# A change to a kernel

A Trainium2 kernel in raw Bass. Each change is traced through the code before it is run; then its result is given, and at the end why.

## The inputs

The reference program's inputs, by name, type and shape:

~~~text
L0_attn_x: float32 [4, 1024, 128]
L0_attn_Wq: float32 [128, 128]
L0_attn_Wk: float32 [128, 128]
L0_attn_Wv: float32 [128, 128]
L0_attn_Wo: float32 [128, 128]
L0_attn_W_down_kv: float32 [128, 32]
L0_attn_W_up_k: float32 [32, 128]
L0_attn_W_up_v: float32 [32, 128]
L0_ffn_w_router: float32 [128, 8]
L0_ffn_fc1_w: float32 [8, 128, 256]
L0_ffn_fc2_w: float32 [8, 128, 128]
L0_ffn_gate_w: float32 [128, 256]
L0_ffn_up_w: float32 [128, 256]
L0_ffn_down_w: float32 [256, 128]
~~~

## The kernel

This version passes the check below. Parts that the changes do not touch are left out, as marked.

~~~python
from contextlib import ExitStack
import numpy as np
import concourse.bass as bass
from concourse import mybir
F32 = mybir.dt.float32
F32R = mybir.dt.float32r
BF16 = mybir.dt.bfloat16
I32 = mybir.dt.int32
U32 = mybir.dt.uint32
ALU = mybir.AluOpType
ACT = mybir.ActivationFunctionType
AX_X = mybir.AxisListType.X
P = 128
HEADS = 16
HD = 8
CLAMP = 10000.0
DECAY_RATE = 0.01 * 0.01
EPS = 1e-5
# ... lines 19 to 25 stand in the diff
    pos = np.arange(S, dtype=np.float64) - S // 2
    rows = np.stack([np.exp(-DECAY_RATE * pos), np.exp(DECAY_RATE * pos)]).astype(np.float32)
    j, i = np.arange(P)[:, None].astype(np.float64), np.arange(P)[None, :].astype(np.float64)
    diag = np.exp(-2 * DECAY_RATE * np.maximum(j - i, 0.0))
# ... lines 30 to 32 left out
    rows_of = [np.tril(np.ones((8, 8)), -1), np.tril(np.ones((GROUP, GROUP)), -1), P * np.arange(GROUP * 4), np.arange(BLOCKS)]
# ... lines 34 to 38 left out
def block_kernel(nc, x, Wq, Wk, Wv, Wo, Wd, Wuk, Wuv, Wr, fc1, fc2, gate_w, up_w, down_w,
                 decay_rows, const_pack, decay_band, out):
    B, S, D = x.shape
    L = Wd.shape[1]
    E, _, F2 = fc1.shape
    F = F2 // 2
    NT = S // P
    HALF = S // 2
    CT = HALF // P
    NCH = B * 2
    QUADS = HEADS // 4
    NQ = NCH * QUADS
    TPC = QUADS * NT
    TILES = NCH * TPC
    NE = E + gate_w.shape[1] // F
    UB = 4
    UNITS = BLOCKS // UB
# ... lines 56 to 59 left out
    for c0, c1, b0, b1 in GROUPS:
# ... lines 61 to 64 left out
    sorted_dram = nc.dram_tensor("sorted_dram", (BLOCKS * P, D), F32, kind="Internal").ap()
    result_dram = nc.dram_tensor("result_dram", (BLOCKS * P, D), F32, kind="Internal").ap()
    expert_dram = nc.dram_tensor("expert_dram", (E, P, 3 * F), F32, kind="Internal").ap()
    raw_dram = nc.dram_tensor("raw_dram", (2, P, S), F32, kind="Internal").ap()
    with ExitStack() as ctx:
        def sb(name, shape, dt=F32):
            return ctx.enter_context(nc.sbuf_tensor(name, shape, dt))
        def sem(name):
            return ctx.enter_context(nc.semaphore(name))
# ... lines 74 to 76 left out
        V = sb("V", [P, 2, NT, HEADS, HD + 1])
# ... lines 78 to 80 left out
        pool_f = sb("pool_f", [P, 2, HALF])
        rows_sb = sb("rows_sb", [P, 2, S])
# ... lines 83 to 104 left out
        testv = sb("testv", [P, 6 * NCH])
        flag = sb("flag", [1, 1], I32)
        small = sb("small", [P, 832])
        onehot = sb("onehot", [P, 2, NCH, CT, E])
        counts = sb("counts", [P, GROUP, CT + 1, E])
        chosen = sb("chosen", [P, CT + 1, E])
        slots = sb("slots", [P, 2, GROUP * CT], U32)
        block_e = sb("block_e", [P, BLOCKS], I32)
        room = sb("room", [P, BLOCKS * E])
# ... lines 114 to 117 left out
        before = cpk[:, 2 * P + 64:3 * P + 64]
# ... lines 119 to 122 left out
            at[0] += n
            return cpk[:, at[0] - n:at[0]]
        before_e, before_c, steps, block_no = const_row(E * E), const_row(GROUP * GROUP), const_row(GROUP * 4), const_row(BLOCKS)
        late = stage[:, :, :, :, :, :].rearrange("p a n m v s -> p (a n m v s)").bitcast(F32)
# ... lines 127 to 134 stand in the diff
        acc = [buf[:, n, :] for buf in (x_tok, xT) for n in range(2)] + [qk[:, n, m, :] for n in range(2) for m in range(2)]
        y_blk = pflat[:, 2 * HALF:4 * HALF].rearrange("p (u s) -> p u s", u=2)
        silu = pflat[:, 4 * HALF:7 * HALF].rearrange("p (u s) -> p u s", u=3)
        hid = pflat[:, 7 * HALF:11 * HALF].rearrange("p (u s) -> p u s", u=4)
# ... lines 139 to 141 left out
        g_qk = kflat[0:HD, 0:4 * S].rearrange("d (k h s) -> d k h s", k=2, h=2)
# ... lines 143 to 146 left out
        g_stat = test[:, 4:8]
        g_part, g_acc, g_out = y_blk[:, 0, :], y_blk[:, 1, :], xT_blk[:, 0, :]
        ps = ctx.enter_context(nc.psum_tensor("ps", [P, 8, HALF], F32))
        bank = [ps[:, n, :] for n in range(8)]
        SLOTS, OUT_BANK, SIDE_BANK, BANKS = 3, 6, 7, 8
        s_pack, s_rows, s_wkv, s_wq, s_wo, s_experts = (sem(n) for n in (
            "pack_loaded", "rows_loaded", "wkv_loaded", "wq_loaded", "wo_wr_loaded", "experts_loaded"))
        experts_joined, rows_cleared, rows_sent = sem("experts_joined"), sem("rows_cleared"), sem("rows_sent")
        x_loaded = [sem("x_loaded0"), sem("x_loaded1")]
        res_loaded = [sem("res_loaded0"), sem("res_loaded1")]
        wkv_added, fold_done, fold_copied = sem("wkv_added"), sem("fold_done"), sem("fold_copied")
        first_turned, first_ready, first_kept, first_v_kept = (sem(n) for n in ("first_turned", "first_ready", "first_kept", "first_v_kept"))
        consts_done = sem("consts_done")
        dve_chain, pool_chain = sem("dve_chain"), sem("pool_chain")
        split_by_dve, split_by_pool = sem("split_by_dve"), sem("split_by_pool")
        squared = sem("squared")
        parts_stored = [sem("parts_stored0"), sem("parts_stored1")]
        first_stored = sem("first_stored")
        stack_loaded = [sem("stack_loaded0"), sem("stack_loaded1")]
        scores_ready, diag_done, exp_done, pv_done, o_evacuated = (sem(n) for n in (
            "scores_ready", "diag_done", "exp_done", "pv_done", "o_evacuated"))
# ... lines 168 to 175 stand in the diff
        var_ready, xn_ready = sem("var_ready"), sem("xn_ready")
        gap_ready, gexp_ready = sem("gap_ready"), sem("gexp_ready")
        var2_ready, rstd2_ready, out_ready = sem("var2_ready"), sem("rstd2_ready"), sem("out_ready")
        stored = sem("stored")
        test_ready = sem("test_ready")
        fast_over = sem("fast_over")
        g_x_in, g_band_in, g_raw_out, g_loaded, g_res_in, g_stored = (sem(n) for n in (
            "g_x_in", "g_band_in", "g_raw_out", "g_loaded", "g_res_in", "g_stored"))
        g_pe, g_dve, g_act, g_chain = sem("g_pe"), sem("g_dve"), sem("g_act"), sem("g_chain")
        gp_pe, gp_dve, g_pairs = sem("gp_pe"), sem("gp_dve"), sem("g_pairs_begun")
        gf_pe, gf_dve, gf_act, gf_pool = sem("gf_pe"), sem("gf_dve"), sem("gf_act"), sem("gf_pool")
# ... lines 187 to 190 left out
        for n in range(2 * TILES):
            c, kt = n // 2 // TPC, n // 2 % NT
            crossings.append(crossings[-1] + crossing(c, kt))
        def side_places(c):
            d, p = c - 1, c + 2
            z = 0 if c % 2 else 4
            places = {("xT", p): (0 if c % 2 else 2,), ("o", 4 * d + 3): (z + (1 if c % 2 else 0),),
                      ("q", p): (z + 2, z + 3) if c % 2 else (z + 1, z + 2), ("a", d): (6 if c % 2 else 7,),
                      ("k", p): (z + 8, z + 9), ("wo", d): (z + 10, z + 11), ("o", 4 * c): (z + 13,),
                      ("x", d): (z + 16,), ("norm", p): (z + 17,), ("lg", d): (z + 18, z + 19), ("o", 4 * c + 1): (z + 21,),
                      ("cnt", d): (z + 24,), ("v", p): (z + 25, z + 26), ("o", 4 * c + 2): (z + 27,)}
            if c == 0:
                places.update({("norm", 0): (14,), ("norm", 1): (15,)})
            if c == NCH - 2:
                places["flag", 0] = (12,)
            gone = [n for n in places if n[0] in ("xT", "q", "k", "v") and p >= NCH or n[0] == "norm" and n[1] >= NCH
                    or n[0] in ("a", "wo", "x", "lg", "cnt") and d < 0 or n[0] == "cnt" and d >= GROUP or n[0] == "o" and n[1] < 0]
            for n in gone:
                del places[n]
            return dict(sorted(places.items(), key=lambda item: item[1]))
        def side_names(c):
            return list(side_places(c))
        numbers = {}
        for c in range(NCH):
            for name in side_names(c):
# ... lines 216 to 234 stand in the diff
            if k + 1 < len(work) and work[k + 1][0] == "unit":
                names += [("T",) + work[k + 1]]
            if k < len(work):
                w = work[k]
                for i in range(2 if w[0] == "shared" else 1):
                    names += [("p",) + w + (i,), ("g",) + w + (i,)]
            if k:
                names += [("dn",) + work[k - 1]]
            if k in LAST_STEPS:
                names += [("last", LAST_STEPS[k])]
            return names
        by_engine = {"dve": 0, "act": 0}
        for k in range(len(work) + 1):
            for name in ring_names(k):
                eng = "act" if name[0] in ("T", "p") or name[:2] == ("dn", "unit") else "dve"
                by_engine[eng] += 1
# ... lines 251 to 260 stand in the diff
        pair_no = {w: i for i, w in enumerate(pairs)}
        def pair_user(i):
            return ("dn",) + pairs[i][:-1]
        at = [0]
# ... lines 265 to 273 left out
        weights = [small_tile(CT * 8, 1) for _ in range(NCH - GROUP)]
        stats2 = [small_tile(CT * 6, 1) for _ in range(2)]
        mv2 = [small_tile(CT * 2, 1) for _ in range(NCH)]
        var2, rstd2, shift2, w1, w2 = ([small_tile(CT) for _ in range(NCH)] for _ in range(5))
        assert at[0] <= small.shape[1], at[0]
# ... lines 279 to 283 left out
        def tok(t):
            return slice(t * P, (t + 1) * P)
# ... lines 286 to 289 left out
        def _(sp):
            def load_x(p):
                sp.dma_start(by_tile(x_tok[:, p % 2, :]), x_half[p]).then_inc(x_loaded[p % 2], 16)
            def load_res(d):
                if d >= 2:
                    sp.wait_ge(side_kept, numbers["wo", d - 2])
# ... lines 296 to 310 left out
            for v in range(2):
                sp.dma_start(rows_sb[:, v, :], decay_rows[v:v + 1, :].to_broadcast([P, S])).then_inc(s_rows, 16)
            sp.wait_ge(split_by_pool, 1)
# ... lines 314 to 326 left out
            sp.wait_ge(split_by_pool, 2)
            store_parts(0, 1, parts_stored[1])
            sp.dma_start(expert_dram[:, :, 0:2 * F], fc1).then_inc(experts_joined, 16)
            sp.dma_start(expert_dram[:, :, 2 * F:3 * F], fc2).then_inc(experts_joined, 16)
# ... lines 331 to 336 stand in the diff
                    sp.wait_ge(scores_ready, 2 * NT * (Q + 1))
                    n = (Q + 2) // QUADS
                    if (Q + 2) % QUADS == 0:
                        if n == 1:
# ... lines 341 to 346 left out
                    load_res(c)
                if g == 1 and c + 2 < NCH:
                    for n in range(2):
                        sp.wait_ge(split_by_pool, 2 * c + 3 + n)
# ... lines 351 to 357 stand in the diff
                    sp.dma_start(dn_sb[:, 0:E, :], fc2.rearrange("e i h -> i e h")).then_inc(s_experts, 16)
# ... lines 359 to 392 stand in the diff
            for i, c in enumerate(FINISH_ORDER):
                sp.wait_ge(out_ready, i + 1)
                sp.dma_start(out_half[c], by_tile(acc[c])).then_inc(stored, 16)
            sp.wait_ge(stored, 16 * NCH)
            sp.sem_inc(fast_over, 1)
            sp.wait_ge(side_kept, numbers["flag", 0])
            fits = sp.value_load(flag[0:1, 0:1], min_val=0, max_val=P)
            with sp.If(fits < P):
                sp.dma_start(g_band, decay_band).then_inc(g_band_in, 16)
                for b in range(B):
                    if b:
                        sp.wait_ge(gp_dve, 5 * b)
                    for h in range(2):
                        sp.dma_start(by_tile(g_x[:, h * HALF:(h + 1) * HALF]), x_half[2 * b + h]).then_inc(g_x_in, 16)
# ... lines 407 to 410 left out
                    with sp.Fori(0, HEADS // 2) as p:
                        sp.wait_ge(g_chain, p * (16 * 9) + (b * 8 * 16 * 9 + 1))
                        for n in range(2):
                            sp.dma_start(g_qk[:, n, :, :],
                                         raw_dram[n, bass.ds(p * 2 * HD, 2 * HD), :].rearrange("(h d) s -> d h s", h=2)).then_inc(g_loaded, 16)
# ... lines 416 to 422 left out
                sp.wait_ge(g_stored, 16 * NCH)
        @block.gpsimd
        def _(pool):
# ... lines 426 to 433 left out
            def split(n, p, v):
# ... lines 435 to 439 left out
                rest(nc.gpsimd.tensor_tensor(lo, pool_f[:, v, :], hi.bitcast(F32), ALU.subtract))
            def split_end():
                pool.wait_ge(pool_chain, links[0])
                pool.sem_inc(split_by_pool, 1)
# ... lines 444 to 446 left out
            def squares_of(p):
                if p:
                    pool.wait_ge(side_kept, numbers["norm", p - 1])
# ... lines 450 to 457 left out
            def ln2_power(c):
                i = FINISH_ORDER.index(c)
                pool.wait_ge(var2_ready, i + 1)
                link(nc.gpsimd.tensor_tensor(rstd2[c], var2[c], mhalf, ALU.pow))
                nc.gpsimd.tensor_tensor(shift2[c], mv2[c][:, :, 0], rstd2[c], ALU.mult).then_inc(rstd2_ready, 1)
# ... lines 463 to 471 stand in the diff
            def fetch(c):
                rows = [b1 * P for c0, c1, b0, b1 in GROUPS if c0 <= c < c1][0]
                if c >= 2:
                    pool.wait_ge(combined, c - 1)
                for s in range(2):
                    for t in range(CT):
                        pool.wait_ge(ring_ready, fetch_after(c, s * CT + t))
                        pool.indirect_dma_start(out=gathered[:, c % 2, s, tok(t)], out_offset=None, in_=result_dram[0:rows, :],
                                                in_offset=bass.IndirectOffsetOnAxis(ap=slots[:, s, c * CT + t:c * CT + t + 1], axis=0),
                                                bounds_check=rows - 1, oob_is_err=False).then_inc(results_gathered[c % 2], 16)
# ... lines 482 to 490 left out
            split(0, 1, 1)
            split_end()
            squares_of(0)
            squares_of(1)
# ... lines 495 to 507 stand in the diff
                        pool.wait_ge(first_stored, 3 * PARTS)
                    if p == 3:
                        pool.wait_ge(parts_stored[1], PARTS)
                    elif p >= 4:
# ... lines 512 to 515 left out
                    pool.wait_ge(side_kept, numbers["k", p])
                    squares_of(p)
                if d >= 0:
                    ln1_rows(d)
                if p < NCH:
                    split(1, p, 0)
                    split(1, p, 1)
# ... lines 523 to 560 stand in the diff
                pool.wait_ge(fast_over, 1)
                for d in range(NCH):
                    pool.wait_ge(gf_dve, 28 * d + 2)
                    nc.gpsimd.tensor_tensor(rstd, var, mhalf, ALU.pow).then_inc(gf_pool, 1)
# ... lines 565 to 569 left out
        def _(act):
# ... lines 571 to 592 left out
            def exponential(n):
                m, j, s = n // 2, n % 2, n % SLOTS
                if m >= 3 and j == 0:
                    act.wait_ge(pv_done, m - 2)
                if crossing(m // TPC, m % NT):
                    act.wait_ge(diag_done, crossings[n + 1])
                else:
                    act.wait_ge(scores_ready, n + 1)
                nc.scalar.activation(probs[:, m % 3, 2 * j:2 * j + 2, :], ps[:, 2 * s:2 * s + 2, :], ACT.Exp, scale=SCALE).then_inc(exp_done, 1)
# ... lines 602 to 609 left out
            act.wait_ge(pv_done, TILES)
            rows_done = 0
            for name in ring_order:
# ... lines 613 to 618 left out
                act.wait_ge(ring_ready, number)
                if name[0] == "T":
                    nc.scalar.activation(xT_blk[:, name[2] % 2, :], ring_bank(name), ACT.Copy).then_inc(ring_by_act, 1)
                elif name[0] == "p":
                    i = pair_no[name[1:]]
                    if i >= 3:
                        act.wait_ge(ring_by_dve, ring[("g",) + pairs[i - 3]][2])
                    nc.scalar.activation(silu[:, i % 3, :], ring_bank(name), ACT.Silu).then_inc(ring_by_act, 1)
                else:
                    u = name[2]
                    if u >= 2:
                        act.wait_ge(results_stored[u % 2], 16 * (u // 2))
# ... lines 631 to 633 left out
            act.wait_ge(side_kept, numbers["flag", 0])
# ... lines 635 to 647 left out
        def _(pe):
            mm = nc.tensor.matmul
            def turn(dst, src):
                for t in range(CT):
                    last = nc.tensor.transpose(dst[:, tok(t)], src[:, tok(t)], ident)
                return last
# ... lines 654 to 657 left out
            turn(bank[0], x_tok[:, 0, :]).then_inc(first_turned, 1)
            pe.wait_ge(fold_copied, 1)
            mm(bank[3][0:L, 0:P], Wd_sb[:, :], wfold[:, 0, :], start=True, stop=True).then_inc(fold_done, 1)
            pe.wait_ge(x_loaded[1], 16)
            turn(bank[1], x_tok[:, 1, :]).then_inc(first_turned, 1)
            pe.wait_ge(fold_copied, 2)
            for n in range(2):
                mm(bank[4 + n][:, 0:P], wfold[0:L, 1, :], Wu_sb[:, n, :], start=True, stop=True).then_inc(fold_done, 1)
            pe.wait_ge(fold_copied, 4)
            pe.wait_ge(first_kept, 1)
            mm(bank[2], wfold[:, 2, :], xT[:, 0, :], start=True, stop=True).then_inc(first_ready, 1)
            pe.wait_ge(s_wq, 16)
            mm(bank[3], Wq_sb[:, :], xT[:, 0, :], start=True, stop=True).then_inc(first_ready, 1)
            pe.wait_ge(first_kept, 2)
            mm(bank[4], wfold[:, 2, :], xT[:, 1, :], start=True, stop=True).then_inc(first_ready, 1)
            mm(bank[5], Wq_sb[:, :], xT[:, 1, :], start=True, stop=True).then_inc(first_ready, 1)
# ... lines 674 to 678 left out
            def scores(n):
# ... lines 680 to 684 left out
                if n >= SLOTS:
                    pe.wait_ge(exp_done, n - SLOTS + 1)
# ... lines 687 to 694 left out
                last.then_inc(scores_ready, 1)
            def outputs(m):
# ... lines 697 to 701 left out
                pe.wait_ge(exp_done, 2 * m + 2)
# ... lines 703 to 705 left out
                last.then_inc(pv_done, 1)
            count = [0]
            def side(name):
                count[0] += 1
                assert numbers[name] == count[0], name
                if count[0] > 1:
                    pe.wait_ge(side_kept, count[0] - 1)
                return bank[SIDE_BANK]
            def turn_x(p):
                dst = side(("xT", p))
                pe.wait_ge(x_loaded[p % 2], 16 * (p // 2 + 1))
                turn(dst, x_tok[:, p % 2, :]).then_inc(side_ready, 1)
# ... lines 718 to 754 left out
            def test_sum():
                dst = side(("flag", 0))
                pe.wait_ge(test_ready, 1)
                mm(dst[0:1, 0:1], test[:, 2:3], ones, start=True, stop=True).then_inc(side_ready, 1)
            def beside(c, t):
                for name, at_tiles in side_places(c).items():
# ... lines 761 to 771 left out
                    elif what == "a":
                        turn(side(name), a_tok[:, k % 2, :]).then_inc(side_ready, 1)
# ... lines 774 to 780 left out
                    elif what == "x":
                        dst = side(name)
                        pe.wait_ge(xn_ready, k + 1)
                        turn(dst, xn[:, k, :]).then_inc(side_ready, 1)
# ... lines 785 to 798 left out
            for m in range(TILES + 1):
                if m + 1 < TILES:
# ... lines 801 to 804 left out
                if m < TILES:
                    beside(m // TPC, m % TPC)
            assert count[0] == SIDE_TOTAL
            ring_count = [0]
            def place(name):
                ring_count[0] += 1
                assert ring[name][0] == ring_count[0], name
                n = ring_count[0] % BANKS
                if ring_count[0] <= BANKS:
                    if n == OUT_BANK:
                        pe.wait_ge(o_evacuated, NQ)
                    elif n == SIDE_BANK:
                        pe.wait_ge(side_kept, SIDE_TOTAL)
                    else:
                        pe.wait_ge(exp_done, 2 * TILES)
                else:
                    number, eng, k = ring[ring_order[ring_count[0] - 1 - BANKS]]
                    pe.wait_ge(ring_by_act if eng == "act" else ring_by_dve, k)
# ... lines 823 to 838 stand in the diff
                        pe.wait_ge(ring_by_dve, ring["last", "x"][2])
                    last = mm(dst, up_sb[:, e, k * F:(k + 1) * F], xnT[:, c, :], start=True, stop=True)
                last.then_inc(ring_ready, 1)
            def down(w):
                dst = place(("dn",) + w)
                hids = [hid[:, i % 4, :] for i, pair in enumerate(pairs) if pair[:-1] == w]
# ... lines 845 to 851 stand in the diff
                        mm(dst[:, tok(t)], hids[0][:, tok(t)], dn_sb[:, E, :], start=True, stop=False)
                        last = mm(dst[:, tok(t)], hids[1][:, tok(t)], dn_sb[:, E + 1, :], start=False, stop=True)
                last.then_inc(ring_ready, 1)
            def last_step(k):
                what = LAST_STEPS[k]
# ... lines 857 to 859 left out
                elif what == "a":
                    pe.wait_ge(ring_by_dve, ring["last", "o"][2])
                    last = turn(dst, a_tok[:, LAST % 2, :])
                elif what == "wo":
                    pe.wait_ge(ring_by_dve, ring["last", "a"][2])
                    last = out_project(dst)
                elif what == "x":
                    pe.wait_ge(xn_ready, NCH)
                    last = turn(dst, xn[:, LAST, :])
                else:
                    pe.wait_ge(ring_by_dve, ring["last", "x"][2])
                    last = route(dst, LAST)
                last.then_inc(ring_ready, 1)
            pe.wait_ge(s_experts, 5 * 16)
            for k in range(len(work) + 1):
# ... lines 875 to 885 left out
            pe.wait_ge(side_kept, numbers["flag", 0])
            fits = pe.value_load(flag[0:1, 0:1], min_val=0, max_val=P)
            with pe.If(fits < P):
                pe.wait_ge(fast_over, 1)
                for b in range(B):
# ... lines 891 to 922 left out
                    for h in range(2):
                        d = 2 * b + h
                        pe.wait_ge(g_chain, (b + 1) * HEADS * NT * 9 + 1)
                        turn(bank[6], g_a[:, h * HALF:(h + 1) * HALF]).then_inc(gf_pe, 1)
# ... lines 927 to 929 left out
                        turn(bank[6], xn[:, 0, :]).then_inc(gf_pe, 1)
# ... lines 931 to 944 left out
        def _(dve):
# ... lines 946 to 970 left out
            nc.vector.memset(V[:, :, :, :, HD:HD + 1], 1.0).then_inc(first_v_kept, 1)
# ... lines 972 to 991 left out
            def keep(name, dst):
                copy(dst, taken(name)).then_inc(side_kept, 1)
# ... lines 994 to 1048 left out
            def order_counts(c0, c1):
                n = c1 - c0
                totals, off = counts[:, c0:c1, CT, :], chunk_off_all[:, c0:c1, :]
                r = room[:, 0:n * E * n].rearrange("p (c e k) -> p c e k", c=n, e=E)
                earlier = before_c.rearrange("p (c k) -> p c k", c=GROUP)[:, c0:c1, c0:c1]
                link(tt(r, totals.rearrange("p k e -> p e k").unsqueeze(1).to_broadcast([P, n, E, n]),
                        earlier.unsqueeze(2).to_broadcast([P, n, E, n]), ALU.mult))
                link(reduce(off, r, AX_X, ALU.add))
                link(tt(total, off[:, n - 1, :], totals[:, n - 1, :], ALU.add))
            def order_blocks(c0, c1):
                n, off = c1 - c0, chunk_off_all[:, c0:c1, :]
                r = room[:, 0:E * n * 4].rearrange("p (e k) -> p e k", e=E)
                link(tt(r, total.unsqueeze(2).to_broadcast([P, E, n * 4]), steps[:, 0:n * 4].unsqueeze(1).to_broadcast([P, E, n * 4]), ALU.is_gt))
                link(reduce(blocks, r, AX_X, ALU.add))
                r = room[:, 0:E * E].rearrange("p (e k) -> p e k", e=E)
                link(tt(r, blocks.unsqueeze(1).to_broadcast([P, E, E]), before_e.rearrange("p (e k) -> p e k", e=E), ALU.mult))
                link(reduce(first_block, r, AX_X, ALU.add))
                rest(tt(past, first_block, blocks, ALU.add))
                link(stt(off, first_block.unsqueeze(1).to_broadcast([P, n, E]), float(P), off, ALU.mult, ALU.add))
            def order_rows(c0, c1, b0):
                n, off = c1 - c0, chunk_off_all[:, c0:c1, :]
                places = counts[:, c0:c1, 0:CT, :]
                link(tt(places, places, off.unsqueeze(2).to_broadcast([P, n, CT, E]), ALU.add))
                r = room[:, 0:2 * n * CT * E].rearrange("p (s c t e) -> p s c t e", s=2, c=n, t=CT)
                for s in range(2):
                    rest(tt(r[:, s], places, onehot[:, s, c0:c1, :, :], ALU.mult))
                dve.wait_ge(dve_chain, links[0])
                f = f_blocks[:, 0:2 * n * CT]
                link(reduce(f, room[:, 0:2 * n * CT * E].rearrange("p (k e) -> p k e", e=E), AX_X, ALU.add))
                ts(slots[:, :, c0 * CT:c1 * CT], f.rearrange("p (s k) -> p s k", s=2), float(b0 * P), None, ALU.add).then_inc(slots_ready, 1)
            def order_experts(b0, b1):
                n = b1 - b0
                r = room[:, 0:n * E].rearrange("p (k e) -> p k e", e=E)
                link(tt(r, past.unsqueeze(1).to_broadcast([P, n, E]), block_no[:, 0:n].unsqueeze(2).to_broadcast([P, n, E]), ALU.is_le))
                link(reduce(f_blocks[:, 0:n], r, AX_X, ALU.add))
                ts(block_e[:, b0:b1], f_blocks[:, 0:n], float(E - 1), None, ALU.min).then_inc(slots_ready, 1)
            def keep_norms(p):
                b = taken(("norm", p))
                rest(nc.vector.reduce_max(nmax[:, 0, p:p + 1], b[0:64, :], AX_X))
                nc.vector.reduce_sum(nmax[:, 1, p:p + 1], b[0:64, :], AX_X).then_inc(side_kept, 1)
# ... lines 1089 to 1101 left out
            def fix_diagonal(n):
# ... lines 1103 to 1106 left out
                dve.wait_ge(scores_ready, n + 1)
                d = ps[:, 2 * s:2 * s + 2, tok(kt % CT)]
                tt(d, d, diag_fix.unsqueeze(1).to_broadcast([P, 2, P]), ALU.mult).then_inc(diag_done, 1)
            def evacuate(Q):
                dve.wait_ge(pv_done, NT * (Q + 1))
                copy(osb[:, Q % 2, :], bank[OUT_BANK]).then_inc(o_evacuated, 1)
            def take(c, t):
                places = side_places(c) if t else side_places(c - 1) if c else {}
                for name, at_tiles in places.items():
# ... lines 1116 to 1120 left out
                    elif what == "o":
                        normalise(taken(name), k).then_inc(side_kept, 1)
                    elif what == "q":
                        if k < 4:
                            dve.wait_ge(squared, k - 1)
                        else:
                            dve.wait_ge(split_by_pool, 2 * (k - 2))
# ... lines 1128 to 1132 left out
                    elif what == "wo":
                        if k == 0:
                            dve.wait_ge(rows_cleared, 16)
                        add_residual(taken(name), k).then_inc(side_kept, 1)
                        dve.wait_ge(side_kept, numbers[name])
                        statistics(y_pre[:, :], stats, mv, var, var_ready)
                    elif what == "v":
                        keep_values(k, taken(name)).then_inc(side_kept, 1)
# ... lines 1141 to 1144 left out
                    elif what == "lg":
                        keep_logits(taken(name)).then_inc(side_kept, 1)
                        dve.wait_ge(side_kept, numbers[name])
                        route_first().then_inc(gap_ready, 1)
                    elif what == "cnt":
                        b = taken(name)
                        copy(counts[:, k, :, :], b[:, 0:(CT + 1) * E].rearrange("p (t e) -> p t e", e=E)).then_inc(side_kept, 1)
                    else:
                        copy(flag[0:1, 0:1], taken(name)[0:1, 0:1]).then_inc(side_kept, 1)
                d = c - 1
                z = 0 if c % 2 else 4
                if t == 5 and c == NCH - 2:
                    bounds_test()
                if t == z + 21 and d >= 0:
                    route_lanes(d)
                    if d < GROUP:
                        choose(d)
                if t == z + 27 and d >= 0:
                    dve.wait_ge(gexp_ready, d + 1)
                    route_weights(d)
# ... lines 1165 to 1181 stand in the diff
                if m + 1 < TILES:
                    fix_diagonal(2 * m + 2)
                    fix_diagonal(2 * m + 3)
                if m and m % NT == 0:
                    evacuate(m // NT - 1)
                if m < TILES:
                    take(m // TPC, m % TPC)
            assert count[0] == SIDE_TOTAL
            dve.wait_ge(split_by_pool, 2 * NCH - 2)
            dve_count = [0]
            def from_ring(name):
                number, eng, k = ring[name]
                dve_count[0] += 1
                assert (eng, k) == ("dve", dve_count[0]), name
                dve.wait_ge(ring_ready, number)
                return ring_bank(name)
            def hidden(w):
                i = pair_no[w]
                b = from_ring(("g",) + w)
                dve.wait_ge(ring_by_act, ring[("p",) + w][2])
                if i >= 4:
                    dve.wait_ge(ring_ready, ring[pair_user(i - 4)][0])
                tt(hid[:, i % 4, :], silu[:, i % 3, :], b, ALU.mult).then_inc(ring_by_dve, 1)
            def add_down(w):
                b = from_ring(("dn",) + w)
                c = w[1]
                if w[0] == "shared":
                    if c >= GROUP:
                        dve.wait_ge(ring_by_dve, ring["dn", "dense", c, E - 1][2])
                    tt(acc[c], b, xn[:, c, :] if c < GROUP else acc[c], ALU.add).then_inc(ring_by_dve, 1)
                    return
                e = w[2]
                if e:
                    dve.wait_ge(ring_by_dve, ring["dn", "dense", c, e - 1][2])
# ... lines 1216 to 1218 left out
                last.then_inc(ring_by_dve, 1)
            def last_step(k):
                what = LAST_STEPS[k]
                b = from_ring(("last", what))
                if what == "o":
                    normalise(b, NQ - 1).then_inc(ring_by_dve, 1)
                elif what == "a":
                    copy(aT[:, :], b).then_inc(ring_by_dve, 1)
                elif what == "wo":
                    add_residual(b, LAST).then_inc(ring_by_dve, 1)
                    dve.wait_ge(ring_by_dve, ring["last", "wo"][2])
                    statistics(y_pre[:, :], stats, mv, var, var_ready)
                elif what == "x":
                    copy(xnT[:, LAST, :], b).then_inc(ring_by_dve, 1)
                else:
                    keep_logits(b).then_inc(ring_by_dve, 1)
                    dve.wait_ge(ring_by_dve, ring["last", "lg"][2])
                    route_first().then_inc(gap_ready, 1)
                    route_lanes(LAST)
                    dve.wait_ge(gexp_ready, NCH)
                    route_weights(LAST)
                    link(route_dense(LAST, weights[LAST - GROUP]))
            finished = [0]
            def combine(c):
                dve.wait_ge(results_gathered[c % 2], 2 * CT * 16 * (c // 2 + 1))
                dve.wait_ge(ring_by_dve, ring["dn", "shared", c][2])
                for s, w in ((0, w1[c]), (1, w2[c])):
                    for t in range(CT):
                        last = stt(acc[c][:, tok(t)], gathered[:, c % 2, s, tok(t)], w[:, t:t + 1], acc[c][:, tok(t)], ALU.mult, ALU.add)
                    if s == 0:
                        link(last)
                last.then_inc(combined, 1)
                dve.wait_ge(combined, c + 1)
            def ln2_statistics(c):
                assert FINISH_ORDER[finished[0]] == c
                finished[0] += 1
                statistics(acc[c], stats2[finished[0] % 2], mv2[c], var2[c], var2_ready, mv2[c][:, :, 0])
            for k in range(len(work) + 1):
                if k < len(work):
                    for i in range(2 if work[k][0] == "shared" else 1):
                        hidden(work[k] + (i,))
                if k and work[k - 1][0] != "unit":
# ... lines 1261 to 1272 stand in the diff
            fits = dve.value_load(flag[0:1, 0:1], min_val=0, max_val=P)
            with dve.If(fits < P):
                dve.wait_ge(fast_over, 1)
                dve.wait_ge(g_band_in, 16)
                dve.sem_inc(g_chain, 1)
                for b in range(B):
# ... lines 1279 to 1281 left out
                    for h in range(2):
                        copy(g_xT[:, h * HALF:(h + 1) * HALF], bank[h]).then_inc(gp_dve, 1)
# ... lines 1284 to 1350 left out
def kernel(**inputs):
# ... lines 1352 to 1357 left out
    for name, a in [(n, inputs[n]) for n in _INS] + list(consts.items()):
        a = np.ascontiguousarray(a)
        arrays[f"in_{name}"] = a
        args.append(nc.dram_tensor(f"in_{name}", a.shape, mybir.dt.from_np(a.dtype), kind="ExternalInput").ap())
# ... lines 1362 to 1365 left out
~~~

## The check

Each version is built for the chip and then run in the instruction-level simulator with its race detector on. The run must end, and the outputs must be finite and agree with the reference within bounds. A version can fail by a data race, a semaphore race, a deadlock, NaN or inf, wrong values, a read of memory that it has not written, or a refusal by the build. The simulator fills memory that was never written with NaN and refuses most reads of bytes that still belong to an earlier tile.

## Change 1, to the kernel above

~~~diff
--- before.py
+++ after.py
@@ -19,7 +19,7 @@
 SCORE_LIMIT = 40.0
 SUM_LIMIT = 1e16
 NPART = 2
-GROUPS = [(0, 4, 0, 40), (4, 6, 40, 64)]
+GROUPS = [(0, 4, 0, 40), (4, 7, 40, 72)]
 GROUP = GROUPS[-1][1]
 BLOCKS = GROUPS[-1][3]
 def shape_constants(S, D):
@@ -127,8 +127,11 @@
         up_sb = late[:, 0:NE * 2 * F].rearrange("p (e n) -> p e n", e=NE)
         dn_sb = late[:, NE * 2 * F:NE * 3 * F].rearrange("p (e n) -> p e n", e=NE)
         kflat = keys[:, :, :, :, :].rearrange("p u h v s -> p (u h v s)").bitcast(F32)
-        wblk = kflat[:, 0:2 * UB * 3 * F].rearrange("p (u k n) -> p u k n", u=2, k=UB)
-        x_blk = kflat[:, 2 * UB * 3 * F:2 * UB * 3 * F + 2 * HALF].rearrange("p (u s) -> p u s", u=2)
+        AHEAD = 4
+        wblk = [w.rearrange("p (k n) -> p k n", k=UB) for w in (
+            rows_sb[:, :, :].rearrange("p v s -> p (v s)")[:, 0:UB * 3 * F], kflat[:, 0:UB * 3 * F], kflat[:, UB * 3 * F:2 * UB * 3 * F],
+            V[:, :, :, :, :].rearrange("p b t h d -> p (b t h d)")[:, 0:UB * 3 * F])]
+        x_blk = [pool_f[:, 0, :], pool_f[:, 1, :], kflat[:, 2 * UB * 3 * F:2 * UB * 3 * F + HALF], kflat[:, 2 * UB * 3 * F + HALF:2 * UB * 3 * F + 2 * HALF]]
         gathered = queries[:, :, :, :].bitcast(F32)
         pflat = probs[:, :, :, :].rearrange("p a h s -> p (a h s)")
         xT_blk = pflat[:, 0:2 * HALF].rearrange("p (u s) -> p u s", u=2)
@@ -168,8 +171,8 @@
         side_ready, side_kept = sem("side_ready"), sem("side_kept")
         chosen_ready, slots_ready = sem("chosen_ready"), sem("slots_ready")
         ring_ready, ring_by_dve, ring_by_act = sem("ring_ready"), sem("ring_by_dve"), sem("ring_by_act")
-        unit_rows_loaded = [sem("unit_rows_loaded0"), sem("unit_rows_loaded1")]
-        blocks_loaded = [sem("blocks_loaded0"), sem("blocks_loaded1")]
+        unit_rows_loaded = [sem(f"unit_rows_loaded{n}") for n in range(AHEAD)]
+        blocks_loaded = [sem(f"blocks_loaded{n}") for n in range(AHEAD)]
         results_stored = [sem("results_stored0"), sem("results_stored1")]
         results_gathered = [sem("results_gathered0"), sem("results_gathered1")]
         combined = sem("combined")
@@ -216,19 +219,20 @@
                 numbers[name] = len(numbers) + 1
         SIDE_TOTAL = len(numbers)
         LAST = NCH - 1
-        work = [("shared", 0), ("shared", 1), ("unit", 0), ("unit", 1)]
-        for c in range(2, GROUP):
-            work += [("shared", c), ("unit", 2 * c - 2), ("unit", 2 * c - 1)]
-        AFTER_FIRST = len(work)
-        for u in range(2 * GROUP - 2, UNITS, 2):
-            work += [("dense", GROUP, u // 2 - GROUP + 1), ("unit", u), ("unit", u + 1)]
-        work += [("dense", GROUP, e) for e in range(UNITS // 2 - GROUP + 1, E)] + [("shared", GROUP)]
-        work += [("dense", LAST, e) for e in range(E)] + [("shared", LAST)]
-        assert 2 * GROUP - 2 == GROUPS[0][3] // UB
-        LAST_STEPS = {0: "o", 1: "a", 2: "wo", 4: "x", 5: "lg"}
-        COMBINE_AFTER = dict(zip((AFTER_FIRST + 5, AFTER_FIRST + 9, AFTER_FIRST + 14, AFTER_FIRST + 18, AFTER_FIRST + 22, len(work)), range(GROUP)))
-        FINISH_ORDER = [0, 1, 2, 6, 3, 4, 5, 7]
-        ROWS_AT = [AFTER_FIRST + k for k in (9, 14, 18, 18, 22)] + [len(work)] * 3
+        shared_before = {0: 0, 4: 1, 8: 2, 12: 3, 15: 4}
+        work = []
+        for u in range(UNITS):
+            if u in shared_before:
+                work += [("shared", shared_before[u])]
+            work += [("unit", u)]
+        work += [("shared", c) for c in range(len(shared_before), GROUP)]
+        for c in range(GROUP, NCH):
+            work += [("dense", c, e) for e in range(E)] + [("shared", c)]
+        FIRST_UNITS = GROUPS[0][3] // UB
+        LAST_STEPS = {0: "o", 1: "a", 2: "wo", 7: "x", 9: "lg"}
+        COMBINE_AFTER = {17: [0], 20: [1], 23: [2], 25: [3], 30: [4], len(work): [5, 6]}
+        FINISH_ORDER = list(range(NCH))
+        ROWS_AT = [21, 24, 26, 31] + [len(work)] * 4
         ring = {}
         def ring_names(k):
             names = []
@@ -251,10 +255,9 @@
                 ring[name] = (len(ring) + 1, eng, by_engine[eng])
         ring_order = list(ring)
         def fetch_after(c, i):
-            n = ring["dn", "unit", GROUPS[0][3] // UB - 1][0] + (2 * CT * c + i) * 8 // 5
-            k = [k for k, cc in COMBINE_AFTER.items() if cc == c][0]
-            assert n <= (ring[("g",) + work[k] + (0,)] if k < len(work) else ring[("dn",) + work[k - 1]])[0]
-            return n
+            n = ring["dn", "unit", (FIRST_UNITS if c < GROUPS[0][1] else UNITS) - 1][0] + (2 * CT * (c % GROUPS[0][1]) + i) * 3 // 2
+            k = [k for k, cc in COMBINE_AFTER.items() if c in cc][0]
+            return min(n, (ring[("g",) + work[k] + (0,)] if k < len(work) else ring[("dn",) + work[k - 1]])[0])
         def ring_bank(name):
             return bank[ring[name][0] % BANKS]
         pairs = [name[1:] for name in ring_order if name[0] == "p"]
@@ -331,6 +334,22 @@
             sp.wait_ge(consts_done, 3)
             sp.dma_start(sorted_dram.rearrange("(u p r) d -> p u (r d)", p=P, r=UB),
                          y_pre[:, :].unsqueeze(1).to_broadcast([P, UNITS, HALF])).then_inc(rows_cleared, 16)
+            def load_registers(n):
+                for j in range(len(block_reg), min(len(block_reg) + n, BLOCKS)):
+                    block_reg.append(sp.value_load(block_e[0:1, j:j + 1], min_val=0, max_val=E - 1))
+            def load_rows(u):
+                if u >= AHEAD:
+                    sp.wait_ge(ring_ready, ring["T", "unit", u - AHEAD][0])
+                if u == FIRST_UNITS:
+                    sp.wait_ge(rows_sent, 2 * GROUP * CT * 16)
+                sp.dma_start(x_blk[u % AHEAD].rearrange("p (k d) -> p k d", k=UB),
+                             sorted_dram[u * HALF:(u + 1) * HALF, :].rearrange("(k p) d -> p k d", p=P)).then_inc(unit_rows_loaded[u % AHEAD], 16)
+            def load_weights(u):
+                if u >= AHEAD:
+                    sp.wait_ge(ring_ready, ring["dn", "unit", u - AHEAD][0])
+                for k in range(UB):
+                    sp.dma_start(wblk[u % AHEAD][:, k, :], expert_dram[bass.ds(block_reg[u * UB + k], 1), :, :].rearrange("o p n -> (o p) n")).then_inc(blocks_loaded[u % AHEAD], 16)
+            block_reg = []
             for Q in range(NQ):
                 c, g = Q // QUADS, Q % QUADS
                 if Q + 2 < NQ:
@@ -351,7 +370,10 @@
                         store_parts(n, c + 2, parts_stored[c % 2])
                 if g == 2 and c + 4 < NCH:
                     load_x(c + 4)
-                if g == 3 and c == GROUP - 1:
+                if c == NCH - 1:
+                    sp.wait_ge(slots_ready, 2)
+                    load_registers(8)
+                if g == 3 and c == NCH - 3:
                     sp.wait_ge(parts_stored[0], 3 * 2 * PARTS)
                     sp.wait_ge(parts_stored[1], 3 * 2 * PARTS + PARTS)
                     sp.dma_start(up_sb[:, 0:E, :], fc1.rearrange("e h n -> h e n")).then_inc(s_experts, 16)
@@ -359,34 +381,26 @@
                     sp.dma_start(up_sb[:, E:NE, 0:F], gate_w.rearrange("h (j n) -> h j n", j=2)).then_inc(s_experts, 16)
                     sp.dma_start(up_sb[:, E:NE, F:2 * F], up_w.rearrange("h (j n) -> h j n", j=2)).then_inc(s_experts, 16)
                     sp.dma_start(dn_sb[:, E:NE, :], down_w.rearrange("(j i) h -> i j h", j=2)).then_inc(s_experts, 16)
+            sp.wait_ge(rows_sent, 2 * GROUPS[0][1] * CT * 16)
+            sp.wait_ge(split_by_pool, 2 * NCH - 2)
+            load_rows(0)
+            load_rows(1)
+            sp.wait_ge(experts_joined, 32)
+            load_weights(0)
+            sp.wait_ge(scores_ready, 2 * TILES)
+            load_weights(1)
+            load_rows(2)
+            load_weights(2)
+            load_rows(3)
+            sp.wait_ge(pv_done, TILES)
+            load_weights(3)
             sp.wait_ge(slots_ready, 4)
-            block_reg = []
-            def load_registers(n):
-                for j in range(len(block_reg), min(len(block_reg) + n, BLOCKS)):
-                    block_reg.append(sp.value_load(block_e[0:1, j:j + 1], min_val=0, max_val=E - 1))
-            load_registers(8 * UB)
-            def load_rows(u):
-                if u >= 2:
-                    sp.wait_ge(ring_ready, ring["T", "unit", u - 2][0])
-                sp.dma_start(x_blk[:, u % 2, :].rearrange("p (k d) -> p k d", k=UB),
-                             sorted_dram[u * HALF:(u + 1) * HALF, :].rearrange("(k p) d -> p k d", p=P)).then_inc(unit_rows_loaded[u % 2], 16)
-            def load_weights(u):
-                if u >= 2:
-                    sp.wait_ge(ring_ready, ring["dn", "unit", u - 2][0])
-                for k in range(UB):
-                    sp.dma_start(wblk[:, u % 2, k, :], expert_dram[bass.ds(block_reg[u * UB + k], 1), :, :].rearrange("o p n -> (o p) n")).then_inc(blocks_loaded[u % 2], 16)
-            sp.wait_ge(experts_joined, 32)
-            sp.wait_ge(scores_ready, 2 * TILES)
-            sp.wait_ge(rows_sent, 2 * GROUP * CT * 16)
-            for u in range(2):
-                load_rows(u)
-                load_weights(u)
             for u in range(UNITS):
-                if u + 2 < UNITS:
-                    load_rows(u + 2)
-                    load_weights(u + 2)
-                if u < 11:
-                    load_registers(3)
+                if u + AHEAD < UNITS:
+                    load_rows(u + AHEAD)
+                    load_weights(u + AHEAD)
+                if u < 10:
+                    load_registers(4)
                 sp.wait_ge(ring_by_act, ring["dn", "unit", u][2])
                 sp.dma_start(result_dram[u * HALF:(u + 1) * HALF, :].rearrange("(k p) d -> p k d", p=P),
                              y_blk[:, u % 2, :].rearrange("p (k d) -> p k d", k=UB)).then_inc(results_stored[u % 2], 16)
@@ -463,9 +477,10 @@
             def gap_power(d):
                 pool.wait_ge(gap_ready, d + 1)
                 nc.gpsimd.tensor_tensor(gexp, ebase, gap, ALU.pow).then_inc(gexp_ready, 1)
-            def send(k, tile):
+            def send(k, begun, n):
                 for s in range(2):
-                    pool.wait_ge(exp_done, 2 * (tile + s))
+                    if n + 2 * s:
+                        pool.wait_ge(begun, n + 2 * s)
                     pool.indirect_dma_start(out=sorted_dram, out_offset=bass.IndirectOffsetOnAxis(ap=slots[:, s, k:k + 1], axis=0),
                                             in_=xn[:, k // CT, tok(k % CT)], in_offset=None,
                                             bounds_check=BLOCKS * P - 1, oob_is_err=False).then_inc(rows_sent, 16)
@@ -495,13 +510,9 @@
             pool.wait_ge(consts_done, 3)
             for c in range(NCH):
                 d, p = c - 1, c + 2
-                if c == GROUP:
+                if c == NCH - 2:
                     for k in range(6, 14):
-                        send(k, TPC * c + 2 * k - 12)
-                if c == GROUP + 1:
-                    pool.wait_ge(slots_ready, 3)
-                    for k in range(16, 21):
-                        send(k, TPC * c + 2 * k - 30)
+                        send(k, exp_done, 2 * (TPC * c + 2 * k - 12))
                 if p < NCH:
                     pool.wait_ge(side_kept, numbers["q", p])
                     if p < 4:
@@ -523,38 +534,30 @@
                     split_end()
                 if d >= 0:
                     gap_power(d)
-                if c == GROUP - 1:
+                if c == NCH - 3:
                     pool.wait_ge(rows_cleared, 16)
                     pool.wait_ge(slots_ready, 1)
                     for k in range(6):
-                        send(k, TPC * c + 21 + 2 * k)
-                if c == GROUP:
+                        send(k, exp_done, 2 * (TPC * c + 21 + 2 * k))
+                if c == NCH - 2:
                     for k in range(14, 16):
-                        send(k, TPC * c + 2 * k)
-                if c == GROUP + 1:
-                    for k in range(21, 24):
-                        send(k, TPC * c + 2 * k - 20)
+                        send(k, exp_done, 2 * (TPC * c + 2 * k))
+            pool.wait_ge(slots_ready, 3)
+            for k in range(GROUPS[0][1] * CT, GROUP * CT):
+                send(k, ring_ready, 3 * (k - GROUPS[0][1] * CT))
             ln1_rows(LAST)
             gap_power(LAST)
-            first_units = GROUPS[0][3] // UB
             for u in range(2):
-                pool.wait_ge(results_stored[u], 16 * first_units // 2)
+                pool.wait_ge(results_stored[u], 16 * FIRST_UNITS // 2)
             fetch(0)
-            fetch(1)
-            ln2_power(0)
-            fetch(2)
-            ln2_power(1)
-            fetch(3)
-            ln2_power(2)
-            ln2_power(6)
-            for u in range(2):
-                pool.wait_ge(results_stored[u], 16 * UNITS // 2)
-            fetch(4)
-            ln2_power(3)
-            fetch(5)
-            ln2_power(4)
-            ln2_power(5)
-            ln2_power(7)
+            for c in range(1, GROUP):
+                if c == GROUPS[1][0]:
+                    for u in range(2):
+                        pool.wait_ge(results_stored[u], 16 * UNITS // 2)
+                fetch(c)
+                ln2_power(c - 1)
+            ln2_power(GROUP - 1)
+            ln2_power(LAST)
             pool.wait_ge(side_kept, numbers["flag", 0])
             fits = pool.value_load(flag[0:1, 0:1], min_val=0, max_val=P)
             with pool.If(fits < P):
@@ -823,16 +826,16 @@
                 return bank[n]
             def turn_block(u):
                 dst = place(("T", "unit", u))
-                pe.wait_ge(unit_rows_loaded[u % 2], 16 * (u // 2 + 1))
-                turn(dst, x_blk[:, u % 2, :]).then_inc(ring_ready, 1)
+                pe.wait_ge(unit_rows_loaded[u % AHEAD], 16 * (u // AHEAD + 1))
+                turn(dst, x_blk[u % AHEAD]).then_inc(ring_ready, 1)
             def up(w, i, k):
                 dst = place(("pg"[k],) + w + (i,))
                 if w[0] == "unit":
                     u = w[1]
                     pe.wait_ge(ring_by_act, ring["T", "unit", u][2])
-                    pe.wait_ge(blocks_loaded[u % 2], UB * 16 * (u // 2 + 1))
+                    pe.wait_ge(blocks_loaded[u % AHEAD], UB * 16 * (u // AHEAD + 1))
                     for b in range(UB):
-                        last = mm(dst[:, tok(b)], wblk[:, u % 2, b, k * F:(k + 1) * F], xT_blk[:, u % 2, tok(b)], start=True, stop=True)
+                        last = mm(dst[:, tok(b)], wblk[u % AHEAD][:, b, k * F:(k + 1) * F], xT_blk[:, u % 2, tok(b)], start=True, stop=True)
                 else:
                     c, e = (w[1], E + i) if w[0] == "shared" else (w[1], w[2])
                     if c == LAST:
@@ -845,7 +848,7 @@
                 pe.wait_ge(ring_by_dve, ring[("g",) + w + (len(hids) - 1,)][2])
                 for t in range(CT):
                     if w[0] == "unit":
-                        last = mm(dst[:, tok(t)], hids[0][:, tok(t)], wblk[:, w[1] % 2, t, 2 * F:3 * F], start=True, stop=True)
+                        last = mm(dst[:, tok(t)], hids[0][:, tok(t)], wblk[w[1] % AHEAD][:, t, 2 * F:3 * F], start=True, stop=True)
                     elif w[0] == "dense":
                         last = mm(dst[:, tok(t)], hids[0][:, tok(t)], dn_sb[:, w[2], :], start=True, stop=True)
                     else:
@@ -1165,17 +1168,16 @@
                     if d >= GROUP:
                         rest(route_dense(d, weights[d - GROUP]))
                 for c0, c1, b0, b1 in GROUPS:
-                    if c == c1:
-                        if t == 29:
-                            dve.wait_ge(side_kept, numbers["cnt", d])
-                            order_counts(c0, c1)
-                        if t == 30:
-                            order_blocks(c0, c1)
-                    if c == c1 + 1:
-                        if t == 1:
-                            order_rows(c0, c1, b0)
-                        if t == 4:
-                            order_experts(b0, b1)
+                    step = TPC * c + t - (TPC * c1 + (0 if c1 % 2 else 4) + 26)
+                    if step == 0:
+                        dve.wait_ge(side_kept, numbers["cnt", c1 - 1])
+                        order_counts(c0, c1)
+                    if step == 1:
+                        order_blocks(c0, c1)
+                    if step == 3:
+                        order_rows(c0, c1, b0)
+                    if step == 4:
+                        order_experts(b0, b1)
             fix_diagonal(0)
             fix_diagonal(1)
             for m in range(TILES + 1):
@@ -1261,12 +1263,9 @@
                     add_down(work[k - 1])
                 if k in LAST_STEPS:
                     last_step(k)
-                if k and work[k - 1] == ("shared", GROUP):
-                    dve.wait_ge(ring_by_dve, ring["dn", "shared", GROUP][2])
-                    ln2_statistics(GROUP)
-                if k in COMBINE_AFTER:
-                    combine(COMBINE_AFTER[k])
-                    ln2_statistics(COMBINE_AFTER[k])
+                for c in COMBINE_AFTER.get(k, []):
+                    combine(c)
+                    ln2_statistics(c)
             dve.wait_ge(ring_by_dve, ring["dn", "shared", LAST][2])
             ln2_statistics(LAST)
             dve.wait_ge(side_kept, numbers["flag", 0])
~~~

### Trace

1. Hunks, in order.
   - `GROUPS` second entry becomes (4, 7, 40, 72), so GROUP=7 and BLOCKS=72.
   - `wblk` and `x_blk` become four buffers each, over `rows_sb`, `kflat`, `V`, `pool_f`.
   - Load semaphores go from 2 to AHEAD=4.
   - `work`, `LAST_STEPS`, `COMBINE_AFTER`, `FINISH_ORDER`, `ROWS_AT` and `fetch_after` are rewritten.
   - SP: load helpers move up, registers load inside the Q loop, first loads wait for part of `rows_sent`.
   - Pool: `send` takes a semaphore; the last 12 tiles are sent after the main loop; fetch order is changed.
   - PE: four-way indexing. DVE: `order_*` calls move and combines become lists.

2. Sizes. The code implies HALF=512, S=1024, CT=4, NT=8, NCH=8, QUADS=4, TPC=32, TILES=256, E=8, F=128; UNITS=18. One weight unit is 4·3·128=1536 floats. `rows_sb` has 2048 per partition, `V` has 2·8·16·9=2304, and `kflat` is used to 2·1536+1024=4096 as before. Each `x_blk` is 512 floats. All are fp32 SBUF, legal for DMA and TensorE. Group 1 needs 24 full blocks plus at most 8 partial ones: 32=72-40. `room` needs at most 40·8=320 of 576. Small-tile sums are partly left out, but `weights` shrinks by 32.

3. Work list. Shared 0..4 sit at 0, 5, 10, 15, 19; units 0..17 fill 1–4, 6–9, 11–14, 16–18, 20–22; shared 5 and 6 are at 23 and 24, dense 7 at 25–32, shared 7 at 33. Length 34. Each `combine(c)` (17, 20, 23, 25, 30, 34) follows the `dn` of its shared step. The only dense chunk uses `weights[0]`. `FINISH_ORDER` 0..7 matches DVE's and Pool's sequence.

4. Can fetches deadlock with ACT rows? Unit 9 is at index 12, its `dn` at k=13, so `results_stored` can reach 80 each. `ln2_power(0)` follows `fetch(1)`, which waits no further than the first `g` of work[20]; the row step is at 21. `fetch(2)` ends by 23 against 24, `fetch(3)` by 25 against 26, `fetch(4)` by 30 against 31. `fetch(6)` needs combined≥5, given at k=30. The cap by `min` closes this, with ACT's row lines left out.

5. Do the late sends block the last chunk? Pool sends k=16..27 wait on `ring_ready` up to 33+2=35, then run `ln1_rows(LAST)`. PE's "x" step at k=7 waits on `xn_ready`. Counting names: k=0 ends at 6, k=1 at 11, k=2 at 16, k=3 at 20, k=4 at 23, k=5 at 29, k=6 at 33, and k=7 places T, p, g, dn at 34–37, then "x" at 38. Value 35 is reached first, so no cycle there.

6. Registers. `load_registers(8)` runs for Q=28..31 after `slots_ready, 2`, giving 32 registers, all below the 40 written by group 0's `order_experts`. In iteration u the loop holds 32+4u registers and `load_weights(u+4)` needs 4u+20. With u<10 the total is 72. Group 1 values are read after `slots_ready, 4`.

7. Buffer owners. `rows_sb` and `pool_f` feed Pool's splits; the last split end is 2·5+3+1=14=2·NCH-2, which SP awaits before `load_rows(0)`. Keys are released by `scores_ready, 2 * TILES` before `load_weights(1)`, and V by `pv_done, TILES` before `load_weights(3)`. Reuse waits on T or dn of u-4, after PE's own load wait, so the four load semaphores cannot mix. `V` has a ones column; whether the fallback branch reads it is left out.

8. Ordering of group steps. For c1=4 step 0 is m=128+4+26=158, after "cnt" 3 is taken near t=29. For c1=7 it is m=224+26=250, and steps 3 and 4 are 253 and 254, inside the loop. `slots_ready` therefore counts 1, 2, 3, 4 in the expected order.

9. The moved wait: does `sp.wait_ge(rows_sent, 2 * GROUPS[0][1] * CT * 16)` prove the group 0 scatters landed? It asks for 2·4·4·16=512. Sends k=0..15 give 32 DMAs of 16, exactly 512. But `send` for k=16 increments the same `rows_sent`, and Pool issues it after only `pool.wait_ge(slots_ready, 3)`; its n is 0, so s=0 has no further wait.

10. Is anything ordering DMA 33 after the completion of DMAs 1..32? Pool has no wait on `rows_sent`. DVE's increments of `slots_ready` come from `order_rows` and `order_experts`, which wait on `dve_chain`. SP's wait does not gate Pool. The later waits on `ring_ready` can hold some sends, but the first pair's s=0 is free. The Trainium skill's page "DMA: Bandwidth & Descriptors" says the 16 engines finish independently and that with two DMAs in flight on one semaphore, the later one's early increments can fill the count. So 512 can be met by 15 from send 32 and 1 from send 33. Different increments can satisfy this wait.

11. Consequence: `load_rows(0)` may read `sorted_dram` before a group 0 row lands. Also `send` names `out=sorted_dram` whole while SP reads units 0..9 from it. The real rows differ by `b0 * P`=5120, so only an accounting by declared range would call that a data race; the printed code does not settle it. The previous single wait was on the full total, which no later increment could reach.

12. Remaining semaphores: `results_stored` at 80 is safe because ACT waits on it before writing unit 10's result; `results_gathered` is split by parity and gated by `combined`. The full `rows_sent` wait, 896, at unit 10 is a total and is sound.

13. Weighing: schedules, sizes and buffer handovers close. The open fault is the mid-stream wait at 512, shared with a send that nothing holds back. A semaphore race is forecast; a data race on `sorted_dram` is the nearest alternative, and a pass would need scatters on one Pool queue to be treated as finishing in order.

Verdict before the run: it fails with a semaphore race (chance of passing: 36 in 100).

### Result

The version failed with a semaphore race.

~~~text
SemaphoreRace: Pool (I-1949) increments semaphore 108:rows_sent from 512 to 528 and is not ordered after SP (I-567)'s wait for it >= 512, which can be met by Pool (I-1805) (incremented it to 16), Pool (I-1809) (incremented it to 32), Pool (I-1813) (incremented it to 48), Pool (I-1817) (incremented it to 64), Pool (I-1821) (incremented it to 80), Pool (I-1825) (incremented it to 96), Pool (I-1829) (incremented it to 112), Pool (I-1833) (incremented it to 128), Pool (I-1837) (incremented it to 144), Pool (I-1841) (incremented it to 160), Pool (I-1845) (incremented it to 176), Pool (I-1849) (incremented it to 192), Pool (I-1853) (incremented it to 208), Pool (I-1857) (incremented it to 224), Pool (I-1861) (incremented it to 240), Pool (I-1865) (incremented it to 256), Pool (I-1869) (incremented it to 272), Pool (I-1873) (incremented it to 288), Pool (I-1877) (incremented it to 304), Pool (I
~~~

## Trying a fix

Steps 9 and 10 found this fault: I-567 is SP's wait for 512, the 32 group 0 scatters times 16, and I-1949 is Pool's next increment, 512 to 528, from send(16). The counted list is cut. A Pool wait for 512 before the late loop orders every later increment after those counted.

~~~diff
--- before.py
+++ after.py
@@ -544,4 +544,5 @@
                         send(k, exp_done, 2 * (TPC * c + 2 * k))
             pool.wait_ge(slots_ready, 3)
+            pool.wait_ge(rows_sent, 2 * GROUPS[0][1] * CT * 16)
             for k in range(GROUPS[0][1] * CT, GROUP * CT):
                 send(k, ring_ready, 3 * (k - GROUPS[0][1] * CT))
~~~

All 32 group 0 scatters are issued before the new wait, so it can end without SP or the late sends, and 512 then needs all their increments. The total of 896 is unchanged. The risk is a hidden data race: late sends name all of sorted_dram while SP reads units 0 to 9, although the real rows start at 5120. If accesses are judged by declared range, the run still fails. Chance of passing: 56 in 100.

The patched version passed the check.

The pass confirms that Pool's own wait for 512 puts every increment from `send(16, ...)` on after the 32 counted ones; the patched version was not run on a chip. It cures the fault. It gives up any overlap of the late scatters with group 0 scatters still in flight, and `ln1_rows(LAST)` stands behind the same wait. The hidden data race that the forecast named did not show.

## Why change 1 failed

The rule comes from the check's message and the skill's DMA page. An increment that a wait did not count is safe when it is ordered after that wait, or after the increments that the wait counted. Issue order on Pool's queue gives neither.

`results_stored` keeps the rule: Pool's wait for 80 is safe, since ACT waits for the same 80 before unit 10's result is written.

Before the change, SP's one wait on `rows_sent` asked for the full total, 2·6·4·16 = 768, which no later increment follows.

On trn2 the fault is real. The DMA page says that early engine increments of a later DMA can fill the count before an earlier one lands, so `load_rows(0)` could read rows not yet scattered. The code leaves about thirty tiles between the last group 0 send and `slots_ready` 3, so this would likely be rare (not run).

The trace in hindsight. The forecast was right, and steps 9 and 10 decided it. The recounts hold: 34 work items, `ring_ready` 35 placed before "x" at 38, 4u+20 registers needed against 32+4u, 896 as the new total. Step 11 left open a data race on `sorted_dram` by declared range. The patched version still leaves some of SP's reads of group 0 rows unordered against later scatters that name the whole tensor, and the check did not object. Its pass also supports the closures in steps 4 to 8, of which step 4 rested partly on ACT row lines left out.

To carry over. When a wait asks for a partial total of a DMA semaphore, check whether every later DMA that increments the same semaphore is ordered after that wait or after the completion of the DMAs it counts; issue order on one queue does neither.
